# A change to a kernel

A Trainium2 kernel in raw Bass. Each change is traced through the code before it is run; then its result is given, and at the end why.

## The inputs

From the reference program:

~~~python
kernel_name = 'mk_adaln_d1_jaxref_r8_c681f4'
~~~

The reference program's inputs, by name, type and shape:

~~~text
L0_attn_x: float32 [8, 512, 128]
L0_attn_w_qkv: float32 [384, 128]
L0_attn_w_out: float32 [128, 128]
L0_attn_b_out: float32 [128]
L0_ffn_k0: bool [256, 512]
L0_ffn_k1: bool [512, 512]
L0_ffn_k2: bool [512, 128]
L0_ffn_s0: float32 []
L0_ffn_s1: float32 []
L0_ffn_s2: float32 []
L0_c: float32 [8, 128]
L0_wmod: float32 [128, 768]
~~~

## The kernel

This version passes the check below. Parts that the changes do not touch are left out, as marked.

~~~python
from contextlib import ExitStack
import numpy as np
import concourse.bass as bass
from concourse import mybir
F32 = mybir.dt.float32
F32R = mybir.dt.float32r
U8 = mybir.dt.uint8
ALU = mybir.AluOpType
ACT = mybir.ActivationFunctionType
RSQRT = ACT.Abs_reciprocal_sqrt
AX_X = mybir.AxisListType.X
P = 128
B = 8
S = 512
D = 128
H = 16
HD = D // H
QUAD = 4
NQ = H // QUAD
TB = S // P
HALF = 2 * S
F = 512
KC = F // P
PARTS = 2
EPS = 1e-5
SCALE = HD ** -0.5
C_HI = -1634.0 / 1024.0
C_LO = -3091.0 / 2.0 ** 23
ROOT = 1.0 + C_HI + C_LO
SQ_SHIFT = -1.5 * ROOT
CUB_ADD = 3.0 + 0.75 * ROOT * ROOT
R_PROD = 4 * HD
R_MAX = R_PROD
R_CON = R_MAX + 2
ROWS = 64
PLACES_Q = ((0, 2), (1, 3))
PLACES_K = ((0, 1), (2, 3))
FIRST_UNITS = 12
GROUPS = B * H
RING = 4
AHEAD = 7
BEHIND = 2
AV_BEHIND = 5
LOADS = 6
FIRST = -1
CHUNKS = 4
assert CHUNKS == KC == TB
MAIN = [
    ("hT", 1, [(0, "a", 4)]), ("q", 1, [(0, "c", 4)]), ("k", 1, [(1, "c", 4)]),
    ("l1_0", -2, [(3, "a", 1), (3, "c", 1), (3, "d", 1), (4, "a", 1)]),
    ("l1_1", -2, [(4, "c", 1), (4, "d", 1), (5, "a", 1), (5, "c", 1)]),
    ("l1_2", -2, [(6, "a", 1), (6, "c", 1), (6, "d", 1), (7, "a", 1)]),
    ("x1", -1, [(8, "a", 4)]),
    ("l1_3", -2, [(9, "a", 1), (9, "c", 1), (9, "d", 1), (10, "a", 1)]),
    ("y", -2, [(10, "c", 1), (10, "d", 1), (11, "a", 1), (11, "c", 1)]),
    ("v", 1, [(12, "c", 4)]), ("h2T", -1, [(13, "c", 4)]),
    ("l0_0", -1, [(14, "a", 4)]), ("l0_1", -1, [(14, "c", 4)]),
    ("l0_2", -1, [(15, "a", 4)]), ("l0_3", -1, [(15, "c", 4)]),
]
MISC = {b: MAIN for b in range(FIRST, B - 1)}
MISC[B - 1] = [
    ("l1_0", -2, [(0, "a", 1), (0, "c", 1), (0, "d", 1), (1, "a", 1)]),
    ("l1_1", -2, [(1, "c", 1), (1, "d", 1), (2, "a", 1), (2, "c", 1)]),
    ("l1_2", -2, [(3, "a", 1), (3, "c", 1), (3, "d", 1), (4, "a", 1)]),
    ("l1_3", -2, [(4, "c", 1), (4, "d", 1), (5, "a", 1), (5, "c", 1)]),
    ("y", -2, [(6, "a", 1), (6, "c", 1), (6, "d", 1), (7, "a", 1)]),
    ("x1", -1, [(8, "a", 4)]), ("h2T", -1, [(11, "c", 4)]),
    ("l0_0", -1, [(12, "a", 4)]), ("l0_1", -1, [(12, "c", 4)]),
    ("l0_2", -1, [(13, "a", 4)]), ("l0_3", -1, [(13, "c", 4)]),
    ("l1_0", -1, [(14, "a", 1), (14, "c", 1), (14, "d", 1), (15, "a", 1)]),
]
MISC[B] = [
    ("l1_1", -2, [(0, "a", 2), (0, "c", 2)]), ("l1_2", -2, [(1, "a", 2), (1, "c", 2)]),
    ("l1_3", -2, [(2, "a", 2), (2, "c", 2)]), ("y", -2, [(3, "a", 2), (3, "c", 2)]),
    ("x1", -1, [(8, "a", 4)]), ("h2T", -1, [(11, "c", 4)]),
    ("l0_0", -1, [(12, "a", 4)]), ("l0_1", -1, [(12, "c", 4)]),
    ("l0_2", -1, [(13, "a", 4)]), ("l0_3", -1, [(13, "c", 4)]),
    ("l1_0", -1, [(14, "a", 2), (14, "c", 2)]), ("l1_1", -1, [(15, "a", 2), (15, "c", 2)]),
]
MISC[B + 1] = [
    ("l1_2", -2, [(0, "a", 2), (0, "c", 2)]), ("l1_3", -2, [(1, "a", 2), (1, "c", 2)]),
    ("y", -2, [(2, "a", 4)]),
]
BY_DVE = ("x1", "v", "y")
MAIN_AT = {"xbg": 6, "wog": 5, "den_sq": 6, "den_inv": 7, "att": 7, "st2": 9, "mv2": 10, "rs2": 11, "x1n": 11,
           "w2g": 8, "st1": 6, "mv1": 7, "rs1": 9, "xn": 10}
AT = {b: MAIN_AT for b in range(FIRST, B)}
AT[B - 1] = MAIN_AT | {"w2g": 4, "st2": 8, "mv2": 9, "rs2": 9, "x1n": 9}
AT[B] = MAIN_AT | {"w2g": 2, "st2": 8, "mv2": 8, "rs2": 9, "x1n": 9}
AT[B + 1] = MAIN_AT | {"w2g": 0}
TAIL = ("att", "x1n")
def live(beta):
    return 0 <= beta < B
def group(m):
    i = m % QUAD
    return m // H, m % H // QUAD, i % 2, i // 2 * 2
def logits_at(m, u):
    i = m % QUAD
    return m // H, m % H // QUAD, i // 2, i % 2 * 2 + u
def adaln_block(nc, x, w_qkv, w_out, b_out, k0, k1, k2, s0, s1, s2, c, wmod, out):
    x_t = x.rearrange("b (t p) d -> p (b t) d", p=P)
    parts_q = nc.dram_tensor("parts_q", (NQ, 2, HD, 4, 2, S), F32, kind="Internal").ap()
    parts_k = nc.dram_tensor("parts_k", (NQ, 2, HD, 4, 2, S), F32, kind="Internal").ap()
    gate_rows = nc.dram_tensor("gate_rows", (B, 3 * D), F32, kind="Internal").ap()
    out_t = out.rearrange("b (t p) d -> p (b t) d", p=P)
    with ExitStack() as ctx:
        def sb(name, shape, dt=F32):
            return ctx.enter_context(nc.sbuf_tensor(name, shape, dt))
        def sem(name):
            return ctx.enter_context(nc.semaphore(name))
        Z = ctx.enter_context(nc.psum_tensor("Z", [P, 2, HALF], F32))
        SA = ctx.enter_context(nc.psum_tensor("SA", [P, 2, S], F32))
        OP = ctx.enter_context(nc.psum_tensor("OP", [P, S], F32))
        MB = ctx.enter_context(nc.psum_tensor("MB", [P, S], F32))
        QH = sb("QH", [P, 2 * NQ, S], F32R)
        KH = sb("KH", [P, 2 * NQ, S], F32R)
        QL = sb("QL", [P, 2 * NQ, S], F32R)
# ... lines 118 to 121 left out
        Vn = sb("Vn", [P, TB, H, HD])
        SQ = sb("SQ", [P, PARTS, S], F32R)
        SK = sb("SK", [P, PARTS, S], F32R)
        mx = sb("mx", [P, 2, QUAD * TB])
        mp = sb("mp", [QUAD * TB, 2, PARTS, P], F32R)
        OT = sb("OT", [P, 2, S])
# ... lines 128 to 131 left out
        hT = sb("hT", [P, S])
# ... lines 133 to 137 left out
        x1 = sb("x1", [P, TB, D])
        x1k = sb("x1k", [P, TB, D])
        x1n = sb("x1n", [P, TB, D])
        h2T = sb("h2T", [P, S])
# ... lines 142 to 156 left out
        st2 = sb("st2", [P, TB, 6])
        mv2 = sb("mv2", [P, TB, 2])
        rs2 = sb("rs2", [P, TB])
# ... lines 160 to 192 left out
        s_wcp = sem("s_wcp")
        s_modp = sem("s_modp")
        s_gatep = sem("s_gatep")
        s_mod = sem("s_mod")
# ... lines 197 to 205 left out
        s_w2g = sem("s_w2g")
        s_hi = sem("s_hi")
        s_parts = {n: sem("s_parts_" + n) for n in "qk"}
        s_z = sem("s_z")
        s_sq = sem("s_sq")
# ... lines 211 to 214 left out
        s_a = sem("s_a")
        s_mx = sem("s_mx")
        s_mt = sem("s_mt")
        s_mh = sem("s_mh")
        s_mp = sem("s_mp")
        s_con = sem("s_con")
        s_rows = sem("s_rows")
        s_mrow = [sem(f"s_mrow{g}") for g in range(NQ)]
        s_qk = [sem(f"s_qk{g}") for g in range(NQ)]
        s_ot = sem("s_ot")
        s_gat = [sem(f"s_gat{g}") for g in range(2)]
        s_vq = sem("s_vq")
        s_one = sem("s_one")
        s_kone = sem("s_kone")
        s_made = {m[0]: sem("made_" + m[0]) for m in MAIN}
        s_taken = {m[0]: sem("taken_" + m[0]) for m in MAIN}
        s_xa = sem("s_xa")
        s_xb = sem("s_xb")
        s_st1 = sem("s_st1")
# ... lines 234 to 246 left out
        s_out = sem("s_out")
        def need(eng, s, n):
            if n > 0:
                eng.wait_ge(s, n)
        order = [(b, i) for b in range(FIRST, B + 2) for i, m in enumerate(MISC[b]) if live(b + m[1])]
        late = [(b, i) for b, i in order if b >= B]
        banks = [MB[:, :], SA[:, 0, :], SA[:, 1, :]]
        def bank_of(b, i):
            if b == FIRST and MISC[b][i][0] == "k":
                return SA[:, 0, :], None
            if (b, i) in late:
                k = late.index((b, i))
                if 0 < k < len(banks):
                    return banks[k], None
                if k:
                    return banks[k % len(banks)], late[k - len(banks)]
            at = order.index((b, i)) - 1
            if at >= 0 and order[at][0] == FIRST and MISC[FIRST][order[at][1]][0] == "k":
                at -= 1
            return MB[:, :], order[at] if at >= 0 else None
        def unit_bank(m, u):
            k = 2 * m + u
            return Z[:, k % 3 - 1, :].rearrange("p (e s) -> p e s", e=2) if k < FIRST_UNITS and k % 3 else SA
        def unit_before(m, u):
            k = 2 * m + u
            return 2 * (k - 2) if k <= FIRST_UNITS else 2 * k
        def alone(m):
            return m % QUAD == 0 and 2 * m >= FIRST_UNITS
        def steps(body):
            for s in range(FIRST * H, (B + 2) * H):
                body(s)
        def at(s, name, beta_off, b, n):
            return AT[b][name] == n and live(b + beta_off)
        block = ctx.enter_context(nc.Block())
        def pe_setup(pe):
            pe.wait_ge(s_id, 2)
            pe.wait_ge(s_silu, 3)
            nc.tensor.transpose(MB[:, 0:B], c_sil, ident[0:B, 0:B]).then_inc(s_csT, 1)
            pe.wait_ge(ld_w, 3 * 16)
            for i in range(4):
                mm = nc.tensor.transpose(SA[:, 0, i * D:(i + 1) * D], w_rows[:, i, :], ident[:, :])
            mm.then_inc(s_wT, 1)
            pe.wait_ge(s_csil, 1)
            for n, i in enumerate((0, 1, 3, 4)):
                mm = nc.tensor.matmul(MB[:, 64 + n * B:64 + (n + 1) * B], wm[:, i * D:(i + 1) * D], csil,
                                 start=True, stop=True)
            mm.then_inc(s_modp, 1)
            for n, i in enumerate((2, 5)):
                mm = nc.tensor.matmul(SA[0:B, 1, n * D:(n + 1) * D], csil, wm[:, i * D:(i + 1) * D],
                                      start=True, stop=True)
            mm.then_inc(s_gatep, 1)
            pe.wait_ge(s_mod, 1)
            pe.wait_ge(s_wcp, 1)
        def misc_product(pe, b, i, chunks):
            name, off = MISC[b][i][:2]
            first, last = chunks[0] == 0, chunks[-1] == CHUNKS - 1
            beta = b + off
            bank, prev = bank_of(b, i)
            if first and prev:
                pb, pi = prev
                pe.wait_ge(s_taken[MISC[pb][pi][0]], pb + MISC[pb][pi][1] + 1)
            elif first and (b, i) in late:
                pe.wait_ge(s_mp, NQ * B)
            bank4 = bank.rearrange("p (t d) -> p t d", t=TB)
            if name == "hT":
                pe.wait_ge(s_xn, beta + 1)
                for t in range(TB):
                    mm = nc.tensor.transpose(bank4[:, t, :], xn[:, t, :], ident[:, :])
            elif name in "qk":
                pe.wait_ge(s_taken["hT"], beta + 1)
                mm = nc.tensor.matmul(bank, (wq if name == "q" else wk)[:, :], hT[:, :], start=True, stop=True)
            elif name == "v":
                for t in range(TB):
                    mm = nc.tensor.matmul(bank4[:, t, :], hT[:, t * P:(t + 1) * P], wv[:, :], start=True, stop=True)
            elif name == "x1":
                pe.wait_ge(s_att, beta + 1)
                pe.wait_ge(s_wog, beta + 1)
                for t in range(TB):
                    mm = nc.tensor.matmul(bank4[:, t, :], num[:, t * P:(t + 1) * P], woG[:, :], start=True, stop=True)
            elif name == "h2T":
                pe.wait_ge(s_x1n, beta + 1)
                for t in range(TB):
                    mm = nc.tensor.transpose(bank4[:, t, :], x1n[:, t, :], ident[:, :])
            elif name[:2] == "l0":
                pe.wait_ge(s_taken["h2T"], beta + 1)
                if beta == 0:
                    pe.wait_ge(s_wts, 2)
                    pe.wait_ge(s_W0, 2)
                m = int(name[3])
                mm = nc.tensor.matmul(bank, W0[:, m * P:(m + 1) * P], h2T[:, :], start=True, stop=True)
            elif name[:2] == "l1":
                if first:
                    for m in range(KC):
                        pe.wait_ge(s_taken[f"l0_{m}"], beta + 1)
                m = int(name[3])
                for kc in chunks:
                    mm = nc.tensor.matmul(bank, W1[:, kc, m * P:(m + 1) * P], hid[0][:, kc, :],
                                          start=(kc == 0), stop=(kc == KC - 1))
            elif name == "y":
                if first:
                    pe.wait_ge(s_w2g, beta + 1)
                    for m in range(KC):
                        pe.wait_ge(s_taken[f"l1_{m}"], beta + 1)
                for t in chunks:
                    for kc in range(KC):
                        mm = nc.tensor.matmul(bank4[:, t, :], hid[1][:, kc, t * P:(t + 1) * P], W2G[:, kc, :],
                                              start=(kc == 0), stop=(kc == KC - 1))
            if last:
                mm.then_inc(s_made[name], 1)
        def pe_step(pe, s):
            b, n = s // H, s % H
            def misc(place):
                for i, (_, off, pieces) in enumerate(MISC[b]):
                    done = 0
                    for step, where, count in pieces:
                        if (step, where) == (n, place) and live(b + off):
                            misc_product(pe, b, i, range(done, done + count))
                        done += count
            def scores(m, h):
                if not 0 <= m < GROUPS:
                    return
                beta, g, r, tb = group(m)
                if m % QUAD == 0 and h == 0:
                    pe.wait_ge(s_mrow[g], (beta + 1) * 2 * PARTS * 16)
                if m == 0:
                    if h == 0:
                        pe.wait_ge(s_rows, 2 * 16)
                    pe.wait_ge(s_mx, 2 * FIRST_UNITS - 2 + 2 * h)
                else:
                    pe.wait_ge(s_cv, 2 * (m - 1) + h + 1)
                keys = slice((tb + h) * P, (tb + h + 1) * P)
                for e in range(2):
                    rows = slice(ROWS * e, ROWS * (e + 1))
                    mm = nc.tensor.matmul(Z[:, h, e * S:(e + 1) * S], KH[rows, 2 * g + r, keys], QH[rows, 2 * g + r, :],
                                          start=True, stop=True)
                mm.then_inc(s_z, 1)
            def logits(m, u, heads):
                if not 0 <= m < GROUPS:
                    return
                beta, g, r, qt = logits_at(m, u)
                if heads[0] == 0:
                    if m == 0 and u == 0:
                        pe.wait_ge(s_gate, 1)
                    if m % QUAD == 0 and u == 0:
                        pe.wait_ge(s_qk[g], (beta + 1) * LOADS * 16)
                    need(pe, s_mx, unit_before(m, u))
                    if m % QUAD == 0 and u == 1 and not alone(m):
                        need(pe, s_mp, m // QUAD)
                else:
                    need(pe, s_mp, m // QUAD)
                for e in heads:
                    rows = slice(ROWS * e, ROWS * (e + 1))
                    nc.tensor.matmul(unit_bank(m, u)[:, e, :], QL[rows, 2 * g + r, qt * P:(qt + 1) * P],
                                     KH[rows, 2 * g + r, :], start=True, stop=True).then_inc(s_a, 1)
            def maxima_across(m):
                if 0 <= m < GROUPS and m % QUAD == QUAD - 1:
                    pe.wait_ge(s_mx, 4 * (m + 1))
                    nc.tensor.transpose(SA[0:QUAD * TB, 1, 0:P], mx[:, m // QUAD % 2, :], ident[:, :]).then_inc(s_mt, 1)
            def with_v(s):
                quad, tb = (s - AV_BEHIND) // QUAD, (s - AV_BEHIND) % QUAD
                if not 0 <= quad < B * NQ:
                    return
                g = quad % NQ
                if tb % 2 == 0:
                    pe.wait_ge(s_p, QUAD * quad + tb + 2)
                if tb == 0:
                    pe.wait_ge(s_vq, quad + 1)
                    need(pe, s_ot, quad)
                for j in range(QUAD):
# ... lines 416 to 424 left out
                logits(m, 0, (1,))
            misc("a")
            logits(m, 1, (0, 1))
            with_v(s)
            scores(s + 1, 1)
            misc("c")
            maxima_across(m)
            logits(m + 1, 0, (0,) if alone(m + 1) else (0, 1))
            misc("d")
        @block.tensor
        def _(pe):
            pe_setup(pe)
            steps(lambda s: pe_step(pe, s))
        def act_setup(act):
            nc.scalar.preload_act_table_set("natural_log_exp_and_others")
            act.wait_ge(ld_c, 16)
            nc.scalar.activation(c_exp, c_rows, ACT.Exp, scale=-1.0).then_inc(s_cexp, 1)
            nc.scalar.preload_act_table_set("abs_reciprocal_sqrt_and_small")
            act.wait_ge(s_shift, 1)
            act.wait_ge(s_mod, 3)
        def act_step(act, s):
            b, n = s // H, s % H
            def square_of(m, h):
                if 0 <= m < GROUPS:
                    i = 2 * m + h
                    act.wait_ge(s_z, i + 1)
                    need(act, s_cv, i - 1)
                    nc.scalar.activation(sq[:, h, :], Z[:, h, :], ACT.Square, bias=shift[:, 0:1]).then_inc(s_sq, 1)
            def prob_of(m):
                if 0 <= m < GROUPS:
                    act.wait_ge(s_fp, m + 1)
                    if m == 0:
                        act.wait_ge(s_wts, 2)
                        act.wait_ge(s_W0, 2)
                        act.wait_ge(s_gw, 16)
                    if m >= RING:
                        act.wait_ge(s_pv, QUAD * ((m - RING) // QUAD) + 2 * (m % QUAD // 2 + 1))
                    nc.scalar.activation(prob[:, m % RING, :], cub[:, m % RING].rearrange("p a n -> p (a n)"), RSQRT)\
                        .then_inc(s_p, 1)
            def take(place):
                for i, (name, off, pieces) in enumerate(MISC[b]):
                    beta = b + off
                    if pieces[-1][:2] == (n, place) and live(beta) and name not in BY_DVE:
                        bank = bank_of(b, i)[0]
                        act.wait_ge(s_made[name], beta + 1)
                        if name == "hT":
                            need(act, s_made["v"], beta)
                            nc.scalar.activation(hT[:, :], bank, ACT.Identity, scale=mod[:, 1, beta:beta + 1],
                                                 bias=mod[:, 0, beta:beta + 1]).then_inc(s_taken["hT"], 1)
                        elif name in "qk":
                            dst = SQ if name == "q" else SK
                            need(act, s_parts[name], beta * 4 * 16)
                            nc.scalar.activation(dst[:, 0, :], bank, ACT.Copy, scale=SCALE if name == "q" else 1.0)\
                                .then_inc(s_hi, 1)
                        elif name == "h2T":
                            need(act, s_made["l0_3"], beta)
                            nc.scalar.activation(h2T[:, :], bank, ACT.Identity, scale=mod[:, 3, beta:beta + 1],
                                                 bias=mod[:, 2, beta:beta + 1]).then_inc(s_taken["h2T"], 1)
                        else:
                            layer, j = int(name[1]), int(name[3])
                            if j == 0:
                                need(act, s_made["y" if layer else "l1_3"], beta)
                            nc.scalar.activation(hid[layer][:, j, :], bank, ACT.Relu, scale=sv[:, layer:layer + 1])\
                                .then_inc(s_taken[name], 1)
            def take_numerators(s):
                quad, tb = (s - AV_BEHIND) // QUAD, (s - AV_BEHIND) % QUAD
                if 0 <= quad < B * NQ and tb == TB - 1:
                    act.wait_ge(s_pv, QUAD * (quad + 1))
                    need(act, s_gat[quad % 2], quad // 2 * QUAD * 16)
                    nc.scalar.activation(OT[:, quad % 2, :], OP[:, :], ACT.Copy).then_inc(s_ot, 1)
            square_of(s + 1, 0)
            take("a")
            if at(s, "den_inv", -1, b, n):
                act.wait_ge(s_dsq, b)
                nc.scalar.activation(den, den, RSQRT).then_inc(s_dinv, 1)
            square_of(s + 1, 1)
            take("c")
            take_numerators(s)
            if at(s, "den_sq", -1, b, n):
                for g in range(2):
                    act.wait_ge(s_gat[g], b * (NQ // 2) * QUAD * 16)
                nc.scalar.activation(den, den, ACT.Square).then_inc(s_dsq, 1)
            prob_of(s - BEHIND)
            take("d")
        @block.scalar
        def _(act):
            act_setup(act)
            steps(lambda s: act_step(act, s))
        def dve_setup(dve):
            nc.vector.memset(eps4[:, :], EPS)
            nc.vector.memset(half4[:, :], -0.5)
            nc.vector.memset(shift[:, :], SQ_SHIFT).then_inc(s_shift, 1)
            dve.wait_ge(s_xa, 16)
            for t in range(TB):
# ... lines 519 to 543 left out
            nc.vector.tensor_copy(wv[:, :], SA[:, 0, 2 * D:3 * D])
            nc.vector.tensor_copy(wo[:, :], SA[:, 0, 3 * D:4 * D]).then_inc(s_wcp, 1)
            dve.wait_ge(s_modp, 1)
            M4 = MB[:, 64:64 + 4 * B].rearrange("p (i b) -> p i b", i=4)
            nc.vector.tensor_copy(mod[:, :, :], M4).then_inc(s_mod, 1)
            dve.wait_ge(s_mod, 1)
            for i in (1, 3):
                nc.vector.tensor_scalar(mod[:, i, :], mod[:, i, :], 1.0, None, ALU.add).then_inc(s_mod, 1)
            nc.vector.memset(KH[:, :, :].bitcast(F32), 1.0).then_inc(s_kone, 1)
        def dve_gates(dve):
            dve.wait_ge(s_gatep, 1)
# ... lines 555 to 578 left out
        def dve_step(dve, s):
            b, n = s // H, s % H
            def cubic(m, h):
                if 0 <= m < GROUPS:
                    dve.wait_ge(s_sq, 2 * m + h + 1)
                    need(dve, s_p, m + 1 - RING)
                    if m == 0 and h == 0:
                        dve.wait_ge(s_rows, 2 * 16)
                    nc.vector.scalar_tensor_tensor(cub[:, m % RING, h, :], sq[:, h, :], CUB_ADD, Z[:, h, :],
                                                   ALU.add, ALU.mult).then_inc(s_cv, 1)
            def maxima(m, u, heads):
                if not 0 <= m < GROUPS:
                    return
                _, _, r, qt = logits_at(m, u)
                dve.wait_ge(s_a, 4 * m + 2 * u + heads[-1] + 1)
                if m % QUAD == 0 and u == 0:
                    need(dve, s_mt, m // QUAD - 1)
                to = mx[:, m // QUAD % 2, :].rearrange("p (e c) -> p e c", e=2)[:, heads[0]:heads[-1] + 1, TB * r + qt]
                nc.vector.tensor_reduce(to, unit_bank(m, u)[:, heads[0]:heads[-1] + 1, :], AX_X, ALU.max)\
                    .then_inc(s_mx, len(heads))
            def take_maxima(m):
                if not (0 < m <= GROUPS and m % QUAD == 0):
                    return
                quad = m // QUAD - 1
                i = quad % 2
                dve.wait_ge(s_mt, quad + 1)
                if quad >= 2:
                    dve.wait_ge(s_mrow[(quad - 2) % NQ], ((quad - 2) // NQ + 1) * 2 * PARTS * 16)
                nc.vector.tensor_scalar(mp[:, i, 0, :], SA[0:QUAD * TB, 1, 0:P], -1.0, None, ALU.mult).then_inc(s_mh, 1)
                dve.wait_ge(s_mh, quad + 1)
                nc.vector.scalar_tensor_tensor(mp[:, i, 1, :], SA[0:QUAD * TB, 1, 0:P], -1.0,
                                               mp[:, i, 0, :].bitcast(F32), ALU.mult, ALU.subtract).then_inc(s_mp, 1)
            def split(b, n):
                for i, (name, off, pieces) in enumerate(MISC[b]):
                    beta = b + off
                    if name in "qk" and (pieces[-1][0] + 1) % H == n and live(beta):
                        src = SQ if name == "q" else SK
                        dve.wait_ge(s_hi, 2 * beta + "qk".index(name) + 1)
                        nc.vector.scalar_tensor_tensor(src[:, 1, :], bank_of(b, i)[0], SCALE if name == "q" else 1.0,
                                                       src[:, 0, :].bitcast(F32), ALU.mult, ALU.subtract)\
                            .then_inc(s_taken[name], 1)
            def take(b, n, places):
                for i, (name, off, pieces) in enumerate(MISC[b]):
                    beta = b + off
                    if not (name in BY_DVE and pieces[-1][0] == n and pieces[-1][1] in places and live(beta)):
                        continue
                    bank4 = bank_of(b, i)[0].rearrange("p (t d) -> p t d", t=TB)
                    dve.wait_ge(s_made[name], beta + 1)
                    if name == "x1":
                        dve.wait_ge(s_xbg, beta + 1)
                        need(dve, s_x1k, beta)
                        need(dve, s_x1n, beta)
                        nc.vector.tensor_tensor(x1[:, :, :], bank4, xb[:, :, :], ALU.add).then_inc(s_taken["x1"], 1)
                    elif name == "v":
                        need(dve, s_vq, NQ * beta)
                        nc.vector.tensor_copy(Vn[:, :, :, :].rearrange("p t h d -> p t (h d)"), bank4)\
                            .then_inc(s_taken["v"], 1)
                    else:
                        need(dve, s_x1k, beta + 1)
                        need(dve, s_out, 16 * beta)
                        nc.vector.tensor_tensor(y[:, :, :], bank4, x1k[:, :, :], ALU.add).then_inc(s_taken["y"], 1)
            def misc():
                if at(s, "st1", 2, b, n):
                    dve.wait_ge(s_xa, 16 * (b + 3))
                    for t in range(TB):
                        bn = nc.vector.bn_stats(st1[:, t, :], xa[:, t, :])
                    bn.then_inc(s_st1, 1)
                if at(s, "mv1", 2, b, n):
                    dve.wait_ge(s_st1, b + 3)
                    need(dve, s_xn, b + 2)
                    for t in range(TB):
                        bn = nc.vector.bn_aggr(mv1[:, t, :], st1[:, t, :])
                    bn.then_inc(s_mv1, 1)
                if at(s, "st2", -1, b, n):
                    dve.wait_ge(s_taken["x1"], b)
                    for t in range(TB):
                        bn = nc.vector.bn_stats(st2[:, t, :], x1[:, t, :])
                    bn.then_inc(s_st2, 1)
                if at(s, "mv2", -1, b, n):
                    dve.wait_ge(s_st2, b)
                    need(dve, s_x1n, b - 1)
                    for t in range(TB):
                        bn = nc.vector.bn_aggr(mv2[:, t, :], st2[:, t, :])
                    bn.then_inc(s_mv2, 1)
                if b == B and at(s, "att", -1, b, n):
                    dve.wait_ge(s_dinv, b)
                    nc.vector.tensor_tensor(num, num, den, ALU.mult).then_inc(s_att, 1)
                if b == B and at(s, "x1n", -1, b, n):
                    dve.wait_ge(s_rs2, b)
                    need(dve, s_made["h2T"], b - 1)
                    for t in range(TB):
                        last = nc.vector.tensor_scalar(x1n[:, t, :], x1[:, t, :], mv2[:, t, 0:1], rs2[:, t:t + 1],
                                                       ALU.subtract, ALU.mult)
                    last.then_inc(s_x1n, 1)
# ... lines 673 to 690 left out
        def _(dve):
            dve_setup(dve)
            steps(lambda s: dve_step(dve, s))
        def root_of(pool, beta, mv, rs, s_ve, s_done):
            nc.gpsimd.tensor_tensor(rs[:, :], mv[:, :, 1], eps4[:, :], ALU.add).then_inc(s_ve, 1)
            pool.wait_ge(s_ve, beta + 1)
            nc.gpsimd.tensor_tensor(rs[:, :], rs[:, :], half4[:, :], ALU.pow).then_inc(s_done, 1)
        def pool_setup(pool):
            nc.gpsimd.memset(ident[:, :], 0.0).then_inc(s_id, 1)
# ... lines 700 to 703 left out
            pool.wait_ge(s_con, 1)
            nc.gpsimd.memset(const_q[0:2 * NQ], C_HI).then_inc(s_con, 1)
            pool.wait_ge(s_shift, 1)
            pool.wait_ge(s_mv1, 1)
# ... lines 708 to 711 left out
            nc.gpsimd.tensor_scalar(W2[:, :, :], k2u, 2.0, -1.0, ALU.mult, ALU.add).then_inc(s_wts, 1)
            nc.gpsimd.memset(QL[:, :, :].bitcast(F32), 0.0).then_inc(s_one, 1)
            nc.gpsimd.memset(QH[:, :, :].bitcast(F32), 0.0).then_inc(s_one, 1)
        def pool_step(pool, s):
            b, n = s // H, s % H
            def square_of(m):
                if 0 <= m < GROUPS:
                    pool.wait_ge(s_cv, 2 * (m + 1))
                    ff = cub[:, m % RING].rearrange("p a n -> p (a n)")
                    nc.gpsimd.tensor_tensor(ff, ff, ff, ALU.mult).then_inc(s_fp, 1)
            def normalise(beta, src, mv, rs, dst, s_rs, s_free, s_done):
                pool.wait_ge(s_rs, beta + 1)
                need(pool, s_free, beta)
                for t in range(TB):
                    last = nc.gpsimd.tensor_scalar(dst[:, t, :], src[:, t, :], mv[:, t, 0:1], rs[:, t:t + 1],
                                                   ALU.subtract, ALU.mult)
                last.then_inc(s_done, 1)
            def v_in(beta, g):
                if live(beta):
                    i = NQ * beta + g
                    pool.wait_ge(s_taken["v"], beta + 1)
                    need(pool, s_pv, QUAD * (i + 1 - NQ))
                    hs = slice(QUAD * g, QUAD * (g + 1))
                    nc.gpsimd.tensor_copy(Vq[:, :, hs, :, 0], Vn[:, :, hs, :]).then_inc(s_vq, 1)
            if n == 0 and live(b - 2):
                pool.wait_ge(s_taken["x1"], b - 1)
                need(pool, s_taken["y"], b - 2)
                nc.gpsimd.tensor_scalar(x1k[:, :, :], x1[:, :, :], 1.0, 0.0, ALU.mult, ALU.add).then_inc(s_x1k, 1)
            if n in (1, 5):
                v_in(b, 2 if n == 1 else 3)
            if n in (13, 14):
                v_in(b + 1, n - 13)
            if at(s, "wog", -1, b, n):
                pool.wait_ge(s_gA, 16 * b)
                need(pool, s_made["x1"], b - 1)
                nc.gpsimd.tensor_tensor(woG[:, :], wo[:, :], gA[:, 0:D], ALU.mult).then_inc(s_wog, 1)
            if at(s, "xbg", -1, b, n):
                pool.wait_ge(s_gA, 16 * b)
                pool.wait_ge(s_xb, 16 * b)
                for t in range(TB):
                    tt = nc.gpsimd.tensor_tensor(xb[:, t, :], xb[:, t, :], gA[:, D:2 * D], ALU.add)
                tt.then_inc(s_xbg, 1)
            if b < B and at(s, "att", -1, b, n):
                pool.wait_ge(s_dinv, b)
                nc.gpsimd.tensor_tensor(num, num, den, ALU.mult).then_inc(s_att, 1)
            if at(s, "w2g", -2, b, n):
                pool.wait_ge(s_gB, 16 * (b - 1))
                need(pool, s_made["y"], b - 2)
# ... lines 760 to 762 left out
            if at(s, "rs1", 2, b, n):
                pool.wait_ge(s_mv1, b + 3)
                need(pool, s_xn, b + 2)
                root_of(pool, b + 2, mv1, rs1, s_ve1, s_rs1)
            if at(s, "rs2", -1, b, n):
                pool.wait_ge(s_mv2, b)
                need(pool, s_x1n, b - 1)
# ... lines 770 to 776 left out
        def _(pool):
            pool_setup(pool)
            steps(lambda s: pool_step(pool, s))
        def sp_setup(sp):
            sp.dma_start(xa[:, :, :], x_t[:, 0:TB, :]).then_inc(s_xa, 16)
            sp.dma_start(c_rows, c).then_inc(ld_c, 16)
            sp.dma_start(w_rows[:, 0:3, :], w_qkv.rearrange("(k p) d -> p k d", p=P)).then_inc(ld_w, 16)
            sp.dma_start(wm, wmod).then_inc(ld_w, 16)
            sp.dma_start(w_rows[:, 3, :], w_out).then_inc(ld_w, 16)
            for i, s in enumerate((s0, s1, s2)):
                sp.dma_start(sv[:, i:i + 1], s.partition_broadcast(P)).then_inc(ld_s, 16)
            sp.dma_start(bo8, b_out.partition_broadcast(B)).then_inc(ld_s, 16)
            sp.dma_start(k0u, k0.rearrange("(a p) n -> p a n", p=P)).then_inc(ld_k, 16)
            sp.dma_start(k1u, k1.rearrange("(a p) n -> p a n", p=P)).then_inc(ld_k, 16)
            sp.dma_start(k2u, k2.rearrange("(a p) n -> p a n", p=P)).then_inc(ld_k, 16)
        def sp_step(sp, s):
            b, n = s // H, s % H
            if n == 0 and live(b - 1):
# ... lines 795 to 797 left out
                sp.dma_start(gA[:, :], gate_rows[b - 1:b, 0:2 * D].partition_broadcast(P)).then_inc(s_gA, 16)
                sp.wait_ge(s_taken["x1"], b - 1) if b > 1 else None
                sp.dma_start(xb[:, :, :], x_t[:, (b - 1) * TB:b * TB, :]).then_inc(s_xb, 16)
            if n == 0 and live(b - 2):
                need(sp, s_w2g, b - 2)
                sp.dma_start(gB[:, :], gate_rows[b - 2:b - 1, 2 * D:3 * D].partition_broadcast(P)).then_inc(s_gB, 16)
            if n == 0 and live(b + 2):
                sp.wait_ge(s_xn, b + 2)
                sp.dma_start(xa[:, :, :], x_t[:, (b + 2) * TB:(b + 3) * TB, :]).then_inc(s_xa, 16)
            if n == 3 and live(b + 1):
                beta = b + 1
                need(sp, s_qk[NQ - 1], beta * LOADS * 16)
                for i, (src, dst, places) in enumerate(((SQ, parts_q, PLACES_Q), (SK, parts_k, PLACES_K))):
                    for a in range(PARTS):
                        if a == 0:
                            sp.wait_ge(s_hi, 2 * beta + i + 1)
                        else:
                            sp.wait_ge(s_taken["qk"[i]], beta + 1)
                        for place in places[a]:
                            to = dst[:, :, :, place].rearrange("g e d r s -> (g e d) r s")
                            sp.dma_start(to, src[:, a, :].bitcast(F32)).then_inc(s_parts["qk"[i]], 16)
            if (s + AHEAD + 4) % QUAD == 0 and 0 <= s + AHEAD + 4 < GROUPS:
                quad = (s + AHEAD + 4) // QUAD
                beta, g = quad // NQ, quad % NQ
                need(sp, s_z, 8 * (quad - NQ + 1))
                if g == 0:
                    sp.wait_ge(s_parts["q"], (beta + 1) * 4 * 16)
                if quad == 0:
                    sp.wait_ge(s_one, 3)
                pairs = slice(2 * g, 2 * g + 2)
                for to, of in ((QL, parts_q), (QH, parts_q), (KH, parts_k)):
                    if to is KH and g == 0:
                        sp.wait_ge(s_parts["k"], (beta + 1) * 4 * 16)
                    if to is KH and quad == 0:
                        sp.wait_ge(s_kone, 1)
                    for e in range(2):
                        sp.dma_start(to[ROWS * e:ROWS * e + R_PROD, pairs, :].bitcast(F32),
                                     of[g, e].rearrange("d c r s -> (d c) (r s)")).then_inc(s_qk[g], 16)
                if quad == 0:
                    sp.wait_ge(s_con, 2)
                    for e in range(2):
                        r = ROWS * e + R_CON
                        sp.dma_start(QH[r:r + 2, :, :].bitcast(F32), const_q).then_inc(s_rows, 16)
            if b == FIRST and n == 9:
                sp.wait_ge(s_gate, 6)
                sp.dma_start(gate_rows, g_row).then_inc(s_gw, 16)
            if (s + AHEAD - 4) % QUAD == 0 and 0 <= s + AHEAD - 4 < GROUPS:
                quad = (s + AHEAD - 4) // QUAD
                g = quad % NQ
                sp.wait_ge(s_mp, quad + 1)
                need(sp, s_z, 8 * (quad - NQ + 1))
                for e in range(2):
                    for a in range(PARTS):
                        r = ROWS * e + R_MAX + a
                        sp.dma_start(QH[r:r + 1, 2 * g:2 * g + 2, :].bitcast(F32), mp[2 * TB * e:2 * TB * (e + 1), quad % 2, a, :].bitcast(F32))\
                            .then_inc(s_mrow[g], 16)
            quad, tb = (s - 1 - AV_BEHIND) // QUAD, (s - 1 - AV_BEHIND) % QUAD
            if 0 <= quad < B * NQ and tb == TB - 1:
                beta, g = quad // NQ, quad % NQ
                sp.wait_ge(s_ot, quad + 1)
                if g == 0:
                    need(sp, s_made["x1"], beta)
                for j in range(QUAD):
                    r = 32 * g + HD * j
                    sp.dma_start(nd[r:r + HD, :, :], OT[32 * j:32 * j + 2 * HD, quad % 2, :]).then_inc(s_gat[quad % 2], 16)
            for name, off, pieces in MISC[b]:
                if name == "y" and live(b + off) and pieces[-1][0] + 1 == n:
                    sp.wait_ge(s_taken["y"], b + off + 1)
                    sp.dma_start(out_t[:, (b + off) * TB:(b + off + 1) * TB, :], y[:, :, :]).then_inc(s_out, 16)
        @block.sync
        def _(sp):
            sp_setup(sp)
            steps(lambda s: sp_step(sp, s))
            sp.wait_ge(s_out, 16 * B)
_INS = ["L0_attn_x", "L0_attn_w_qkv", "L0_attn_w_out", "L0_attn_b_out", "L0_ffn_k0", "L0_ffn_k1", "L0_ffn_k2",
        "L0_ffn_s0", "L0_ffn_s1", "L0_ffn_s2", "L0_c", "L0_wmod"]
def kernel(**inputs):
# ... lines 875 to 879 left out
    for name in _INS:
# ... lines 881 to 884 left out
        args.append(nc.dram_tensor(name, a.shape, mybir.dt.from_np(a.dtype), kind="ExternalInput").ap())
    out = nc.dram_tensor("out", (B, S, D), F32, kind="ExternalOutput").ap()
# ... lines 887 to 890 left out
~~~

## The check

Each version is built for the chip and then run in the instruction-level simulator with its race detector on. The run must end, and the outputs must be finite and agree with the reference within bounds. A version can fail by a data race, a semaphore race, a deadlock, NaN or inf, wrong values, a read of memory that it has not written, or a refusal by the build. The simulator fills memory that was never written with NaN and refuses most reads of bytes that still belong to an earlier tile.

## Change 1, to the kernel above

~~~diff
--- before.py
+++ after.py
@@ -41,38 +41,38 @@
 AHEAD = 7
 BEHIND = 2
 AV_BEHIND = 5
-LOADS = 6
+LOADS = 4
 FIRST = -1
 CHUNKS = 4
 assert CHUNKS == KC == TB
 MAIN = [
-    ("hT", 1, [(0, "a", 4)]), ("q", 1, [(0, "c", 4)]), ("k", 1, [(1, "c", 4)]),
-    ("l1_0", -2, [(3, "a", 1), (3, "c", 1), (3, "d", 1), (4, "a", 1)]),
-    ("l1_1", -2, [(4, "c", 1), (4, "d", 1), (5, "a", 1), (5, "c", 1)]),
-    ("l1_2", -2, [(6, "a", 1), (6, "c", 1), (6, "d", 1), (7, "a", 1)]),
-    ("x1", -1, [(8, "a", 4)]),
-    ("l1_3", -2, [(9, "a", 1), (9, "c", 1), (9, "d", 1), (10, "a", 1)]),
-    ("y", -2, [(10, "c", 1), (10, "d", 1), (11, "a", 1), (11, "c", 1)]),
-    ("v", 1, [(12, "c", 4)]), ("h2T", -1, [(13, "c", 4)]),
-    ("l0_0", -1, [(14, "a", 4)]), ("l0_1", -1, [(14, "c", 4)]),
-    ("l0_2", -1, [(15, "a", 4)]), ("l0_3", -1, [(15, "c", 4)]),
+    ("hT", 1, [(0, "c", 4)]), ("q", 1, [(0, "d", 4)]), ("k", 1, [(1, "d", 4)]),
+    ("l1_0", -2, [(2, "c", 1), (2, "d", 1), (3, "c", 1), (3, "d", 1)]),
+    ("l1_1", -2, [(4, "c", 1), (4, "d", 1), (5, "c", 1), (5, "d", 1)]),
+    ("l1_2", -2, [(6, "c", 1), (6, "d", 1), (7, "c", 1), (7, "d", 1)]),
+    ("x1", -1, [(8, "c", 4)]),
+    ("l1_3", -2, [(9, "c", 1), (9, "d", 1), (10, "c", 1), (10, "d", 1)]),
+    ("y", -2, [(11, "c", 1), (11, "d", 1), (12, "c", 1), (12, "d", 1)]),
+    ("v", 1, [(13, "c", 4)]), ("h2T", -1, [(13, "d", 4)]),
+    ("l0_0", -1, [(14, "c", 4)]), ("l0_1", -1, [(14, "d", 4)]),
+    ("l0_2", -1, [(15, "c", 4)]), ("l0_3", -1, [(15, "d", 4)]),
 ]
 MISC = {b: MAIN for b in range(FIRST, B - 1)}
 MISC[B - 1] = [
-    ("l1_0", -2, [(0, "a", 1), (0, "c", 1), (0, "d", 1), (1, "a", 1)]),
-    ("l1_1", -2, [(1, "c", 1), (1, "d", 1), (2, "a", 1), (2, "c", 1)]),
-    ("l1_2", -2, [(3, "a", 1), (3, "c", 1), (3, "d", 1), (4, "a", 1)]),
-    ("l1_3", -2, [(4, "c", 1), (4, "d", 1), (5, "a", 1), (5, "c", 1)]),
-    ("y", -2, [(6, "a", 1), (6, "c", 1), (6, "d", 1), (7, "a", 1)]),
-    ("x1", -1, [(8, "a", 4)]), ("h2T", -1, [(11, "c", 4)]),
-    ("l0_0", -1, [(12, "a", 4)]), ("l0_1", -1, [(12, "c", 4)]),
-    ("l0_2", -1, [(13, "a", 4)]), ("l0_3", -1, [(13, "c", 4)]),
-    ("l1_0", -1, [(14, "a", 1), (14, "c", 1), (14, "d", 1), (15, "a", 1)]),
+    ("l1_0", -2, [(0, "c", 1), (0, "d", 1), (1, "c", 1), (1, "d", 1)]),
+    ("l1_1", -2, [(2, "c", 1), (2, "d", 1), (3, "c", 1), (3, "d", 1)]),
+    ("l1_2", -2, [(4, "c", 1), (4, "d", 1), (5, "c", 1), (5, "d", 1)]),
+    ("l1_3", -2, [(6, "c", 1), (6, "d", 1), (7, "c", 1), (7, "d", 1)]),
+    ("x1", -1, [(8, "c", 4)]),
+    ("y", -2, [(9, "c", 1), (9, "d", 1), (10, "c", 1), (10, "d", 1)]),
+    ("h2T", -1, [(11, "d", 4)]),
+    ("l0_0", -1, [(12, "c", 4)]), ("l0_1", -1, [(12, "d", 4)]),
+    ("l0_2", -1, [(13, "c", 4)]), ("l0_3", -1, [(13, "d", 4)]),
+    ("l1_0", -1, [(14, "c", 1), (14, "d", 1), (15, "c", 1), (15, "d", 1)]),
 ]
 MISC[B] = [
-    ("l1_1", -2, [(0, "a", 2), (0, "c", 2)]), ("l1_2", -2, [(1, "a", 2), (1, "c", 2)]),
-    ("l1_3", -2, [(2, "a", 2), (2, "c", 2)]), ("y", -2, [(3, "a", 2), (3, "c", 2)]),
-    ("x1", -1, [(8, "a", 4)]), ("h2T", -1, [(11, "c", 4)]),
+    ("l1_1", -2, [(0, "c", 4)]), ("l1_2", -2, [(2, "c", 2), (4, "d", 2)]), ("l1_3", -2, [(5, "c", 4)]),
+    ("x1", -1, [(8, "a", 4)]), ("y", -2, [(8, "c", 4)]), ("h2T", -1, [(11, "c", 4)]),
     ("l0_0", -1, [(12, "a", 4)]), ("l0_1", -1, [(12, "c", 4)]),
     ("l0_2", -1, [(13, "a", 4)]), ("l0_3", -1, [(13, "c", 4)]),
     ("l1_0", -1, [(14, "a", 2), (14, "c", 2)]), ("l1_1", -1, [(15, "a", 2), (15, "c", 2)]),
@@ -81,11 +81,11 @@
     ("l1_2", -2, [(0, "a", 2), (0, "c", 2)]), ("l1_3", -2, [(1, "a", 2), (1, "c", 2)]),
     ("y", -2, [(2, "a", 4)]),
 ]
-BY_DVE = ("x1", "v", "y")
+BY_DVE = ("x1", "y")
 MAIN_AT = {"xbg": 6, "wog": 5, "den_sq": 6, "den_inv": 7, "att": 7, "st2": 9, "mv2": 10, "rs2": 11, "x1n": 11,
            "w2g": 8, "st1": 6, "mv1": 7, "rs1": 9, "xn": 10}
 AT = {b: MAIN_AT for b in range(FIRST, B)}
-AT[B - 1] = MAIN_AT | {"w2g": 4, "st2": 8, "mv2": 9, "rs2": 9, "x1n": 9}
+AT[B - 1] = MAIN_AT | {"w2g": 4, "mv2": 9, "rs2": 10, "x1n": 10}
 AT[B] = MAIN_AT | {"w2g": 2, "st2": 8, "mv2": 8, "rs2": 9, "x1n": 9}
 AT[B + 1] = MAIN_AT | {"w2g": 0}
 TAIL = ("att", "x1n")
@@ -221,6 +221,7 @@
         s_rows = sem("s_rows")
         s_mrow = [sem(f"s_mrow{g}") for g in range(NQ)]
         s_qk = [sem(f"s_qk{g}") for g in range(NQ)]
+        s_qh = [sem(f"s_qh{g}") for g in range(NQ)]
         s_ot = sem("s_ot")
         s_gat = [sem(f"s_gat{g}") for g in range(2)]
         s_vq = sem("s_vq")
@@ -278,6 +279,20 @@
         def at(s, name, beta_off, b, n):
             return AT[b][name] == n and live(b + beta_off)
         block = ctx.enter_context(nc.Block())
+        def write_parts(eng, name, beta):
+            src, dst, places = (SQ, parts_q, PLACES_Q) if name == "q" else (SK, parts_k, PLACES_K)
+            for a in range(PARTS):
+                if a == 0:
+                    eng.wait_ge(s_hi, 2 * beta + "qk".index(name) + 1)
+                else:
+                    eng.wait_ge(s_taken[name], beta + 1)
+                for place in places[a]:
+                    to = dst[:, :, :, place].rearrange("g e d r s -> (g e d) r s")
+                    eng.dma_start(to, src[:, a, :].bitcast(F32)).then_inc(s_parts[name], 16)
+        def read_parts(eng, to, of, g, s_done):
+            for e in range(2):
+                eng.dma_start(to[ROWS * e:ROWS * e + R_PROD, 2 * g:2 * g + 2, :].bitcast(F32),
+                              of[g, e].rearrange("d c r s -> (d c) (r s)")).then_inc(s_done[g], 16)
         def pe_setup(pe):
             pe.wait_ge(s_id, 2)
             pe.wait_ge(s_silu, 3)
@@ -291,12 +306,13 @@
                 mm = nc.tensor.matmul(MB[:, 64 + n * B:64 + (n + 1) * B], wm[:, i * D:(i + 1) * D], csil,
                                  start=True, stop=True)
             mm.then_inc(s_modp, 1)
+            pe.wait_ge(s_mod, 1)
+            pe.wait_ge(s_wcp, 1)
+        def pe_gates(pe):
             for n, i in enumerate((2, 5)):
                 mm = nc.tensor.matmul(SA[0:B, 1, n * D:(n + 1) * D], csil, wm[:, i * D:(i + 1) * D],
                                       start=True, stop=True)
             mm.then_inc(s_gatep, 1)
-            pe.wait_ge(s_mod, 1)
-            pe.wait_ge(s_wcp, 1)
         def misc_product(pe, b, i, chunks):
             name, off = MISC[b][i][:2]
             first, last = chunks[0] == 0, chunks[-1] == CHUNKS - 1
@@ -367,6 +383,7 @@
                     return
                 beta, g, r, tb = group(m)
                 if m % QUAD == 0 and h == 0:
+                    pe.wait_ge(s_qh[g], (beta + 1) * 2 * 16)
                     pe.wait_ge(s_mrow[g], (beta + 1) * 2 * PARTS * 16)
                 if m == 0:
                     if h == 0:
@@ -431,6 +448,8 @@
             maxima_across(m)
             logits(m + 1, 0, (0,) if alone(m + 1) else (0, 1))
             misc("d")
+            if b == FIRST and n == 1:
+                pe_gates(pe)
         @block.tensor
         def _(pe):
             pe_setup(pe)
@@ -476,6 +495,10 @@
                             need(act, s_parts[name], beta * 4 * 16)
                             nc.scalar.activation(dst[:, 0, :], bank, ACT.Copy, scale=SCALE if name == "q" else 1.0)\
                                 .then_inc(s_hi, 1)
+                        elif name == "v":
+                            need(act, s_vq, NQ * beta)
+                            nc.scalar.activation(Vn[:, :, :, :].rearrange("p t h d -> p (t h d)"), bank, ACT.Copy)\
+                                .then_inc(s_taken["v"], 1)
                         elif name == "h2T":
                             need(act, s_made["l0_3"], beta)
                             nc.scalar.activation(h2T[:, :], bank, ACT.Identity, scale=mod[:, 3, beta:beta + 1],
@@ -506,6 +529,11 @@
                 nc.scalar.activation(den, den, ACT.Square).then_inc(s_dsq, 1)
             prob_of(s - BEHIND)
             take("d")
+            if b == FIRST and n == 1:
+                write_parts(nc.scalar, "k", 0)
+                act.wait_ge(s_kone, 1)
+                act.wait_ge(s_parts["k"], 4 * 16)
+                read_parts(nc.scalar, KH, parts_k, 0, s_qk)
         @block.scalar
         def _(act):
             act_setup(act)
@@ -629,10 +657,6 @@
                         need(dve, s_x1k, beta)
                         need(dve, s_x1n, beta)
                         nc.vector.tensor_tensor(x1[:, :, :], bank4, xb[:, :, :], ALU.add).then_inc(s_taken["x1"], 1)
-                    elif name == "v":
-                        need(dve, s_vq, NQ * beta)
-                        nc.vector.tensor_copy(Vn[:, :, :, :].rearrange("p t h d -> p t (h d)"), bank4)\
-                            .then_inc(s_taken["v"], 1)
                     else:
                         need(dve, s_x1k, beta + 1)
                         need(dve, s_out, 16 * beta)
@@ -739,8 +763,8 @@
                 nc.gpsimd.tensor_scalar(x1k[:, :, :], x1[:, :, :], 1.0, 0.0, ALU.mult, ALU.add).then_inc(s_x1k, 1)
             if n in (1, 5):
                 v_in(b, 2 if n == 1 else 3)
-            if n in (13, 14):
-                v_in(b + 1, n - 13)
+            if n in (14, 15):
+                v_in(b + 1, n - 14)
             if at(s, "wog", -1, b, n):
                 pool.wait_ge(s_gA, 16 * b)
                 need(pool, s_made["x1"], b - 1)
@@ -807,15 +831,10 @@
             if n == 3 and live(b + 1):
                 beta = b + 1
                 need(sp, s_qk[NQ - 1], beta * LOADS * 16)
-                for i, (src, dst, places) in enumerate(((SQ, parts_q, PLACES_Q), (SK, parts_k, PLACES_K))):
-                    for a in range(PARTS):
-                        if a == 0:
-                            sp.wait_ge(s_hi, 2 * beta + i + 1)
-                        else:
-                            sp.wait_ge(s_taken["qk"[i]], beta + 1)
-                        for place in places[a]:
-                            to = dst[:, :, :, place].rearrange("g e d r s -> (g e d) r s")
-                            sp.dma_start(to, src[:, a, :].bitcast(F32)).then_inc(s_parts["qk"[i]], 16)
+                need(sp, s_qh[NQ - 1], beta * 2 * 16)
+                write_parts(sp, "q", beta)
+                if beta > 0:
+                    write_parts(sp, "k", beta)
             if (s + AHEAD + 4) % QUAD == 0 and 0 <= s + AHEAD + 4 < GROUPS:
                 quad = (s + AHEAD + 4) // QUAD
                 beta, g = quad // NQ, quad % NQ
@@ -824,15 +843,12 @@
                     sp.wait_ge(s_parts["q"], (beta + 1) * 4 * 16)
                 if quad == 0:
                     sp.wait_ge(s_one, 3)
-                pairs = slice(2 * g, 2 * g + 2)
-                for to, of in ((QL, parts_q), (QH, parts_q), (KH, parts_k)):
-                    if to is KH and g == 0:
+                read_parts(sp, QL, parts_q, g, s_qk)
+                if quad > 0:
+                    if g == 0:
                         sp.wait_ge(s_parts["k"], (beta + 1) * 4 * 16)
-                    if to is KH and quad == 0:
-                        sp.wait_ge(s_kone, 1)
-                    for e in range(2):
-                        sp.dma_start(to[ROWS * e:ROWS * e + R_PROD, pairs, :].bitcast(F32),
-                                     of[g, e].rearrange("d c r s -> (d c) (r s)")).then_inc(s_qk[g], 16)
+                    read_parts(sp, KH, parts_k, g, s_qk)
+                read_parts(sp, QH, parts_q, g, s_qh)
                 if quad == 0:
                     sp.wait_ge(s_con, 2)
                     for e in range(2):
~~~

### Trace

1. The diff, in order.
- `LOADS` goes from 6 to 4, the number of DMAs counted on `s_qk[g]`.
- The `MISC` tables move products to places "c" and "d", chiefly touching bank MB, plus SA and MB for `late`.
- `BY_DVE` loses "v". `AT[B - 1]` shifts the st2, rs2 and x1n steps.
- New semaphores `s_qh[g]`. New helpers `write_parts` (SQ/SK to DRAM) and `read_parts` (DRAM to QL/QH/KH).
- `pe_gates` moves the gate matmuls (SA bank 1) to step b = -1, n = 1.
- `scores` gains a wait on `s_qh[g]`.
- ACT takes "v" into Vn. The DVE branch is removed.
- ACT writes `parts_k` for beta 0 and loads KH for g 0 at n = 1.
- Pool's `v_in` moves to n = 14, 15.
- SP at n = 3 writes q always and k only for beta > 0. The SP loads become QL, then KH if quad > 0, then QH on `s_qh`.

2. Load counts. QL gives 2 DMAs and KH gives 2, so `s_qk[g]` rises by 64 per beta, matching `LOADS * 16`. QH gives 2 on `s_qh[g]`, so 32, matching `(beta + 1) * 2 * 16`. For g = 0, beta = 0, the QL pair comes from SP and the KH pair from ACT. The wait for 64 needs both, whichever lands first. For beta = 1 the wait is 128, again the full total. Counts close.

3. Reuse of parts_q. At n = 3 the next write waits on `s_qk[NQ - 1]` at `beta * LOADS * 16` and on `s_qh[NQ - 1]` at `beta * 2 * 16`. For beta = 1 that is 64 and 32, so QL, KH and QH of g = 3 are in. Earlier groups could still be in flight by queue order alone, but the `scores` and `logits` waits feed `s_z`, and the SP `need(sp, s_z, 8 * (quad - NQ + 1))` for quad 4 comes later. The changed code only splits the existing g = 3 guard over two semaphores, and no new gap is shown by this hunk.

4. `pe_gates` and SA. Does the gate product collide with the k product? In FIRST, k uses `SA[:, 0, :]` and gates use `SA[0:B, 1, ...]`, a different bank. The setup transposes fill only SA bank 0, and PE waits `s_wcp` before going on. The first unit on SA is `logits(0, 0, ...)`, which waits `s_gate` and `s_qk[0] >= 64`. The latter includes KH, which needs `s_parts["k"]`, hence `s_taken["k"]`. The call site of `dve_gates` is left out. PE reaches `pe_gates` after waiting only for hT taken, so a DVE wait there has no visible cycle back.

5. ACT at b = -1, n = 1. `take("d")` makes the hi part of k, so `s_hi` = 2. `write_parts` then waits `s_taken["k"] >= 1`, which DVE's `split` gives at n = 2 since `(1 + 1) % 16 == 2`. DVE at n = 2 needs `s_hi >= 2`, already given. No deadlock. ACT then waits `s_kone` and `s_parts["k"] >= 64` and loads only g = 0 of KH. HWDGE DMAs from ACT are legal.

6. "v" on ACT. Vn flattened is 4·16·8 = 512 elements, equal to the bank. ACT may read PSUM and write SBUF. The wait `need(act, s_vq, NQ * beta)` guards the overwrite. Pool's quarters 2 and 3 are made at n = 1 and 5, before n = 13. Pool's reads wait `s_taken["v"]`, and n = 14 follows 13. Closes.

7. Late tables. In MISC[B - 1], x1 (beta 6) now precedes y (beta 5). x1's take needs `s_x1k >= 6`, given at n = 0 of b = 7, and y needs the same, so there is no cycle. In MISC[B], x1 (beta 7) needs `s_x1k >= 7`, given at n = 0 of b = 8 with `s_taken["y"] >= 6`, which b = 7 gave. l1_2 spans steps 2 to 4 in its own bank. Its next user waits `late[k - 3]`. Closes.

8. SP's KH loads. Who orders SP's first KH read behind ACT's writes of `parts_k`? Trace SP from s = -16.
- s = -16: waits `s_xn >= 1`.
- s = -13 (n = 3, beta 0): `write_parts(sp, "q", 0)` waits `s_hi >= 1` and `s_taken["q"] >= 1`. `if beta > 0` skips k.
- s = -11, quad 0: waits `s_parts["q"] >= 64` and `s_one >= 3`, loads QL, skips `if quad > 0`, loads QH, waits `s_con >= 2`.
- s = -7, quad 1: g = 1, and `need(sp, s_z, 8 * (1 - 4 + 1))` is negative, so no wait. QL is loaded. Then `if g == 0` is false, so the `s_parts["k"]` wait is skipped, and `read_parts(sp, KH, parts_k, 1, s_qk)` issues.
Before the change, SP passed the quad 0 wait on `s_parts["k"]`, and quads 1 to 3 inherited it. That wait now lives only on ACT.

9. Is there an indirect order? ACT's four DMAs write `dst[:, :, :, place]`, all g, so `parts_k[1]` included. Their completion is seen only by ACT. SP's waits so far are `s_xn`, `s_hi >= 1`, `s_taken["q"]`, `s_parts["q"]`, `s_one` and `s_con`. The first q increments precede ACT's k writes. The printed Pool setup has no wait on ACT's DMAs. Part of it is left out, though its constants and memsets are not users of `parts_k`. The `s_gate >= 6` wait at n = 9 stands after the load in the step and does not speak of the DMA either. The Trainium skill's DMA page states that nothing orders DMAs but the completion semaphore, and that one which reads what another wrote must be issued after that wait. SP and ACT are different queues too. So the DRAM bytes of `parts_k[1]` are written and read unordered. Quad 2 at s = -3 reads likewise, and quad 3 at s = 1 has no `s_parts["k"]` wait either.

10. The `s_kone` wait was lost on SP as well. DVE's memset of KH precedes its `split` of q in program order, and SP waits `s_taken["q"]`, so that write-after-write has a path. This narrower suspicion closes through DVE's strict FIFO queue.

11. Weighing. Counts, banks and late tables hold. The missing order between ACT's `parts_k` stores and SP's KH load for quad 1 is present on every schedule as an unordered pair, even if timing usually lands the store first. Stale or NaN data would be only a consequence on unlucky timing. The forecast is a data race on `parts_k`.

Verdict before the run: it fails with a data race (chance of passing: 9 in 100).

### Result

The version failed with a data race.

~~~text
RaceCondition: Single-core race (core 0)
READ(parts_k) without proper synchronization with prior op WRITE(parts_k) that updates s_parts_k to 16, but this READ only waited on s_parts_k >= 0. Both are SDMA packets (numbered per (queue, engine) ring, over the whole run, in the order their producers registered them): prior is packets on HWDGE queue of Activation (qActDynamicHW) engines 0,1,2,3,4,5,6,7,8,9,10,11,12,13,14,15 (#0 on engine 0); current is packets on HWDGE queue of SP (qSPDynamicHW) engines 0,1,2,3,4,5,6,7,8,9,10,11,12,13,14,15 (#25 on engine 0): different DMA queues, and nothing but a waited semaphore orders packets across q [cut]
Prior Instruction I-3255 : ACT DMACopy wait:S[s_hi]>=2 out=[dt.float32@parts_k_set:[[4096, 64], [512, 2], [1, 512]]] in=[dt.float32@SK_set:[[1024, 128], [1, 1], [1, 512]]] queue=qActDynamicHW mode=Copy oob_is_err=True cce_op=AluOpType.bypass single_packet=False ant_dge_precooked=False  update:S[s_parts_k]+=16
Current Instruction I-7401 :  SP DMACopy out=[dt.float32@KH_set+1024:[[4096, 32], [1, 1024]]] in=[dt.float32@parts_k_set+65536:[[1024, 32], [1, 1024]]] queue=qSPDynamicHW mode=Copy oob_is_err=True cce_op=AluOpType.bypass single_packet=False ant_dge_precooked=True  update:S[s_qk1]+=16
~~~

## Trying a fix

Steps 8 and 9 found this: the READ of `parts_k+65536` into `KH_set+1024`, updating `s_qk1`, is SP's quad 1 load, which waited on `s_parts_k >= 0`; the WRITE is ACT's. SP needs the count of 64 before quad 1, the first KH load it issues.

~~~diff
--- before.py
+++ after.py
@@ -846,5 +846,5 @@
                 read_parts(sp, QL, parts_q, g, s_qk)
                 if quad > 0:
-                    if g == 0:
+                    if g == 0 or quad == 1:
                         sp.wait_ge(s_parts["k"], (beta + 1) * 4 * 16)
                     read_parts(sp, KH, parts_k, g, s_qk)
~~~

At quad 1 beta is 0, so SP waits for 64, the sum of ACT's four stores; quads 2 and 3 follow on SP. ACT issues those stores at step -15 without needing SP's step -7, so no cycle appears. SP's k stores for beta 1 also come after the wait. The remaining risk is a second fault in the moved tables or in left-out lines, hidden by this early report. Chance of passing: 83 in 100.

The patched version passed the check.

The run confirms that the race on `parts_k` is gone and that no second fault shows, in the simulator; the patched version was not run on a chip. The patch cures the fault: at quad 1 SP now waits for all four of ACT's stores. The wait also holds back what SP issues after it, such as the QH load of quad 1, and the change keeps the k stores of beta 0 and the first KH load on ACT. No other printed place needs the same wait.

## Why change 1 failed

The rule that decides the case is in both the message and the Trainium skill's page on DMA: only a waited completion semaphore orders a DMA behind another queue's write. In the kernel before the change, SP waited for `s_parts["k"]` at quad 0, and that wait protected the later quads of beta 0.

A chip would be exposed to stale bytes in KH. Whether it would hit them is not run.

The trace in hindsight. The forecast before the first run was right, and steps 8 and 9 decided it. Step 4 is false in "after waiting only for hT taken": PE also waits `s_xn` >= 1 in the hT product. That step also rested on the left-out `dve_gates` call site. Step 9 lists quad 3 at s = 1 beside the racing reads. It has no `s_parts["k"]` wait, but SP has already waited `s_mp` >= 1 at s = -3, after the quad 2 load, and that needs `s_qk[0]` >= 64 and so ACT's own wait; only quads 1 and 2 were exposed. Step 3 left the `parts_q` guard loosely argued. The loads of the earlier groups stand before those of g = 3 in the same SP rings, so the full counts of g = 3 also mean that their reads are over; the later quad 4 wait adds nothing to this. The patched version keeps the hunks of steps 2 to 7 and 10 unchanged and passes in the simulator.

To carry over. When the first trip of a load or store moves to another DMA queue, check whether the wait that moved with it also covered later trips on the old queue, and trace the next trip's read for a completion wait of its own.
